# A change to a kernel

A Trainium2 kernel in raw Bass. Each change is traced through the code before it is run; then its result is given, and at the end why.

## The inputs

From the reference program:

~~~python
kernel_name = 'mk_lm_tower_d1_tok_ids768_r4_43e9fb'
~~~

The reference program's inputs, by name, type and shape:

~~~text
x: int32 [64, 128]
L0_tok_weight: float32 [50257, 192]
L0_attn_gate1: float32 []
L0_attn_in_proj_w: float32 [1030, 192]
L0_attn_conv_w: float32 [640, 4]
L0_attn_conv_b: float32 [640]
L0_attn_dt_bias: float32 [6]
L0_attn_A_log: float32 [6]
L0_attn_D: float32 [6]
L0_attn_norm_w: float32 [384]
L0_attn_out_proj_w: float32 [192, 384]
L0_ffn_Wsc: float32 [192, 4]
L0_ffn_bsc: float32 [4]
L0_ffn_W1c: float32 [4, 192, 768]
L0_ffn_b1c: float32 [4, 768]
L0_ffn_W2c: float32 [4, 768, 192]
L0_ffn_b2c: float32 [4, 192]
L0_ffn_Wsu: float32 [192, 4]
L0_ffn_bsu: float32 [4]
L0_ffn_W1u: float32 [4, 192, 768]
L0_ffn_b1u: float32 [4, 768]
L0_ffn_W2u: float32 [4, 768, 192]
L0_ffn_b2u: float32 [4, 192]
~~~

## The kernel

This version passes the check below. Parts that the changes do not touch are left out, as marked.

~~~python
from contextlib import ExitStack
import concourse.bass as bass
from concourse import mybir
F32 = mybir.dt.float32
I32 = mybir.dt.int32
BF16 = mybir.dt.bfloat16
ALU = mybir.AluOpType
ACT = mybir.ActivationFunctionType
AX = mybir.AxisListType
ds = bass.ds
P = 128
SEQS, L = 64, 128
NT = SEQS * L
D = 192
DB = D - P
GS = 4
NG = SEQS // GS
# ... lines 18 to 23 left out
F = 768
FC = F // P
FH = F // 2
# ... lines 27 to 42 stand in the diff
MAGIC = 12582912.0
QMAX, QEPS, LNEPS = 127.0, 1e-8, 1e-5
NO_SLOT = 40000.0
STEPS = dict(quant=4, clip=4, tap=10, dt0=1, soft=12, ssd=4, h1=2, pick1=1, pick2=11, find=6)
def wait(eng, sem, value):
    if not (isinstance(value, int) and value <= 0):
        eng.wait_ge(sem, value)
def wait_apart(eng, sem, value, marks):
    if not (isinstance(value, int) and value <= 0):
        eng.wait_ge(sem, value)
        if not isinstance(value, int):
            eng.sem_inc(marks, 1)
class Chain:
    def __init__(self, eng, sem, turn, steps):
        self.eng, self.sem, self.base, self.steps, self.n = eng, sem, turn * steps, steps, 0
    def __call__(self, ins, marks=None):
        self.n += 1
        ins.then_inc(self.sem, 1)
        if marks is None:
            self.eng.wait_ge(self.sem, self.base + self.n)
        else:
            wait_apart(self.eng, self.sem, self.base + self.n, marks)
    def end(self):
# ... lines 66 to 82 left out
def build(nc, A, out):
    with ExitStack() as ctx:
        def sb(name, shape, dt=F32, c=ctx):
            return c.enter_context(nc.sbuf_tensor(name, shape, dt))
        def sem(name):
            return ctx.enter_context(nc.semaphore(name))
        def bank(name):
            return ctx.enter_context(nc.psum_tensor(name, [P, 512], F32))
        hr_dram = nc.dram_tensor("hr_dram", [NT + P, 2 * D], F32, kind="Internal").ap()
        list_c = nc.dram_tensor("list_c", [NLIST, 1], I32, kind="Internal").ap()
        list_u = nc.dram_tensor("list_u", [NLIST, 1], I32, kind="Internal").ap()
        out_rows = out.rearrange("b l c -> (b l) c")
        ident = sb("ident", [P, P])
# ... lines 96 to 107 left out
        ohu = sb("ohu", [P, SEQS, NE])
        acc = sb("acc", [P, GS + 1, NE])
        w1a = sb("w1a", [P, NE * F])
# ... lines 111 to 122 stand in the diff
        cw, cb = sb("cw", [P, XT, TAPS], c=a), sb("cb", [P, XT], c=a)
        wo = sb("wo", [P, ZT, D], c=a)
        nw, dskip = sb("nw", [P, ZT], c=a), sb("dskip", [P, ZT], c=a)
# ... lines 126 to 163 left out
        w1a_u = sb("w1a_u", [P, NE * F])
        w1b_u = sb("w1b_u", [P, NE * FH])
        w2s_u = sb("w2s_u", [P, NE * FC * D])
        b1s_u, b2s_u = sb("b1s_u", [P, NE * FC]), sb("b2s_u", [P, NE * D])
        key, cmp_, eqk = sb("key", [P, NE, SEQS]), sb("cmp_", [P, NE, SEQS]), sb("eqk", [P, NE, SEQS])
        scn, tmp = sb("scn", [P, NE, SEQS]), sb("tmp", [P, NE, SEQS])
        thr, cand, tot, step, need = (sb(n, [P, NE]) for n in ("thr", "cand", "tot", "step", "need"))
        zero = sb("zero", [P, SEQS])
# ... lines 172 to 187 stand in the diff
        PFC, OUTC = 0, 128
        s_ids, s_wa, s_wc, s_wu, s_fill = sem("token_ids"), sem("weights_a"), sem("weights_c"), sem("weights_u"), sem("lists_filled")
        s_const, s_prep, s_pe_, s_sig = sem("constants"), sem("prepared"), sem("exp_a_log"), sem("exp_gate")
        s_idx = sem("gather_index")
        s_gath = [sem(f"gathered{p}") for p in range(2)]
        s_ve, s_rstd, s_xn, s_hx = sem("var1"), sem("rstd1_s"), sem("xn_s"), sem("hx_s")
        s_tr1, s_xt = sem("transposed1"), sem("xt_s")
        s_mm, s_ci, s_cv, s_xbc, s_z = sem("projected"), sem("conv_started"), sem("conv_done"), sem("xbc_s"), sem("z_s")
        s_zc = sem("z_copied")
        s_nm2, s_nr2 = sem("mean_times_rstd"), sem("shift2_s")
        s_dab, s_u, s_dt = sem("dt_abs"), sem("dt_exp"), sem("dt_s")
        s_side, s_sdc, s_sdt = sem("side_products"), sem("side_copied"), sem("side_transposed")
        s_sl, s_sg, s_e, s_cx, s_xd, s_m, s_yp, s_yd, s_y2 = (sem(n) for n in (
            "seg_left", "seg_sums", "decays", "cb_and_x", "xd_s", "mixed", "y_product", "y_read", "y_gated"))
        s_sq, s_ms, s_rs, s_o, s_h1, s_ve2, s_rstd2, s_xn2 = (sem(n) for n in (
            "y_squared", "mean_square", "rms", "out_product", "h1_s", "var2", "rstd2_s", "xn2_s"))
        s_tr2, s_x2t, s_d, s_el, s_oh, s_pf, s_dest = (sem(n) for n in (
            "transposed2", "x2t_s", "logits", "router_exp", "one_hot", "prefixes", "dest_s"))
        s_st = [sem(f"stored{p}") for p in range(2)]
        s_sc = [sem(f"listed{p}") for p in range(2)]
        c_pool = sem("pool_chain")
        ch = {n: sem(f"chain_{n}") for n in STEPS}
        s_cmp, s_cnt, s_tab, s_slot = sem("compared"), sem("counted"), sem("tiles_listed"), sem("slots_found")
        s_s4 = sem("slot_copied")
        s_su = [sem(f"listed_u{p}") for p in range(2)]
        s_dts, s_free = sem("dt_values"), sem("stage_a_done")
        marks_dve, marks_pe, marks_pool, marks_act, marks_sp = (
            sem(f"marks_{n}") for n in ("dve", "pe", "pool", "act", "sp"))
        c_setup, c_find = sem("chain_setup"), sem("chain_lists")
        block = ctx.enter_context(nc.Block())
# ... lines 218 to 240 stand in the diff
        def load_expert(eng, e, to, names, done):
            w1a_, w1b_, w2_ = to
            w1, w2 = (A[n] for n in names)
            eng.dma_start(w1a_[:, ds(e * F, F)], w1[ds(e, 1), 0:P, :].rearrange("e p f -> p (e f)")).then_inc(done, 16)
            for n in range(2):
                eng.dma_start(w1b_[n * DB:(n + 1) * DB, ds(e * FH, FH)],
# ... lines 247 to 270 stand in the diff
            for dst_, src in (
                (win_a[:, :], A["w_in"][0:P, :]), (win_b[:, :], A["w_in"][P:D, :]),
# ... lines 273 to 281 left out
            ):
                sp.dma_start(dst_, src).then_inc(s_wa, 16)
            sp.wait_ge(s_const, 1)
            sp.dma_start(list_u.rearrange("(p n) o -> p (n o)", p=P), fill[:, :]).then_inc(s_fill, 16)
            sp.dma_start(hr_dram[NT:NT + P, :], zrow[:, :]).then_inc(s_fill, 16)
            sp.wait_ge(s_xn, 1)
            load_biases(sp, (b1s, b2s), ("b1c", "b2c"), s_wc)
            for e in range(NE):
                load_expert(sp, e, (w1a, w1b, w2s), ("w1c", "w2c"), s_wc)
            def body(i, u):
                g = stages(i, u)[3]
                if g is not None:
# ... lines 294 to 301 stand in the diff
            def link(ins):
                chain[0] += 1
                ins.then_inc(c_pool, 1)
                pool.wait_ge(c_pool, chain[0])
# ... lines 306 to 318 left out
            for s_ in (s_oh, s_el, s_dest, s_x2t, s_d, *s_st):
                pool.sem_inc(s_, CREDIT)
# ... lines 321 to 323 left out
            def gather(g, u):
# ... lines 325 to 328 left out
                for j in range(GS):
                    nc.gpsimd.indirect_dma_start(
                        out=gath[:, p, j, :], out_offset=None, in_=A["table"][:, :],
                        in_offset=bass.IndirectOffsetOnAxis(ap=gidx[:, p, j:j + 1], axis=0)).then_inc(s_gath[p], 16)
            def body(i, u):
# ... lines 334 to 357 left out
                if g1 is not None:
                    wait_apart(pool, s_ve, g1 + 1, marks_pool)
                    nc.gpsimd.tensor_tensor(rstd1[:, u % 2, :], ve1[:, u % 2, :], neghalf[:, :], ALU.pow).then_inc(s_rstd, 1)
                    first = isinstance(g1, int) and g1 == 0
# ... lines 362 to 388 left out
                if g5 is not None:
                    p = u % 2
                    wait_apart(pool, s_dest, CREDIT + g5 + 1, marks_pool)
                    for j in range(GS):
                        nc.gpsimd.indirect_dma_start(
                            out=list_c[:, :], out_offset=bass.IndirectOffsetOnAxis(ap=desti[:, p, j:j + 1], axis=0),
                            in_=toki[:, p, j:j + 1], in_offset=None).then_inc(s_sc[p], 16)
            gather(0, 0)
            for p in range(2):
                half = slice(p * (P // 2), (p + 1) * (P // 2))
                nc.gpsimd.dma_start(list_c.rearrange("(p n) o -> p (n o)", p=P)[half, :], fill[half, :]).then_inc(s_sc[p], 16)
            for p in range(2):
                pool.wait_ge(s_sc[p], FILLED)
            pool.wait_ge(s_fill, 32)
            pipeline(pool, body)
            def list_dropped(i, p, half):
                g = 2 * i + p
                if half == 0:
                    wait_apart(pool, s_su[p], 64 * i, marks_pool)
                    nc.gpsimd.tensor_copy(slot4[:, p, :], slot_u[:, ds(GS * g, GS)])
                    nc.gpsimd.tensor_copy(tok4[:, p, :], tok[:, ds(GS * g, GS)]).then_inc(s_s4, 1)
                    wait_apart(pool, s_s4, g + 1, marks_pool)
                for j in range(GS // 2 * half, GS // 2 * (half + 1)):
                    nc.gpsimd.indirect_dma_start(
# ... lines 413 to 477 stand in the diff
            nc.scalar.activation(nega[:, :], nega[:, :], ACT.Exp).then_inc(s_pe_, 1)
            nc.scalar.activation(gate[:, :], gate[:, :], ACT.Exp, scale=-1.0).then_inc(s_sig, 1)
            def body(i, u):
# ... lines 481 to 511 left out
                def from_tp(g, k, half):
                    rows = (P, DB)[half]
# ... lines 514 to 561 left out
                if g4 is not None:
                    p = (u + 1) % 2
                    act.wait_ge(s_nr2, g4 + 1)
                    for j in range(GS):
                        last = nc.scalar.activation(hr[:, p, j, D:2 * D], hr[:, p, j, 0:D], ACT.Identity,
# ... lines 567 to 612 stand in the diff
            pe.wait_ge(s_const, 1)
            pe.wait_ge(s_wa, n_wa)
            pe.wait_ge(s_prep, 1)
            def body(i, u):
# ... lines 617 to 693 left out
                def out_product(q):
                    if g4 is None:
                        return
                    wait(pe, s_h1, 2 * g4 + q)
                    if q == 0:
                        pe.wait_ge(s_ms, g4 + 1)
                        wait(pe, s_dab, cap(g4 + 3))
                        if not (isinstance(g4, int) and g4 < 1):
                            pe.wait_ge(s_d, CREDIT + g4)
                    for j in range(2):
                        for c in range(ZT):
                            last = mmul(misc[:, OUTC + j * D:OUTC + (j + 1) * D],
                                        ybuf[:, (u + 1) % 2, c, (2 * q + j) * L:(2 * q + j + 1) * L],
                                        wo[:, c, :], start=(c == 0), stop=(c == ZT - 1))
                    last.then_inc(s_o, 1)
                def to_tp(g, k, half):
                    if g is None:
                        return
                    rows, c0 = (P, DB)[half], half * P
# ... lines 713 to 766 left out
                prefixes()
                y(3)
# ... lines 769 to 827 stand in the diff
            ts, tt, stt = v.tensor_scalar, v.tensor_tensor, v.scalar_tensor_tensor
            n_setup = [0]
            def link(ins):
                n_setup[0] += 1
                ins.then_inc(c_setup, 1)
                dve.wait_ge(c_setup, n_setup[0])
# ... lines 834 to 838 left out
            ts(nega[:, :], nega[:, :], -1.0, None, ALU.mult).then_inc(s_prep, 1)
# ... lines 840 to 1058 left out
            def link(ins):
                nf[0] += 1
                ins.then_inc(c_find, 1)
                dve.wait_ge(c_find, nf[0])
            dve.wait_ge(s_dest, CREDIT + NG)
            dve.sem_inc(s_cmp, 1)
            link(v.tensor_copy(trow[:, 0, :], iota[:, :]))
            dve.wait_ge(s_cnt, 1)
            def turn_table(m, counts):
                link(tt(lst[:, 0, :], counts, base_e[:, :], ALU.subtract))
                link(ts(lst[:, 1, :], lst[:, 0, :], float(TL - 1), 1.0 / TL, ALU.add, ALU.mult))
                link(ts(lst[:, 1, :], lst[:, 1, :], 0.5 - 0.5 / TL, MAGIC, ALU.subtract, ALU.add))
                link(ts(lst[:, 1, :], lst[:, 1, :], MAGIC, None, ALU.subtract))
                link(ts(lst[:, 1, 0:1], lst[:, 1, 0:1], 1.0, None, ALU.max))
                link(v.tensor_copy(lst[:, 2, 0:1], lst[:, 1, 0:1]))
# ... lines 1074 to 1080 stand in the diff
                    link(ts(r[:, 3, :], r[:, 0, :], lst[:, 2, e:e + 1], None, ALU.is_ge))
                    tt(r[:, 2, :], r[:, 2, :], r[:, 3, :], ALU.add)
                    link(stt(out=r[:, 1, :], in0=r[:, 3, :], scalar=lst[:, 3, e:e + 1], in1=r[:, 1, :],
# ... lines 1084 to 1111 stand in the diff
            confb = conf[:, :].unsqueeze(1).broadcast_to([P, NE, SEQS])
            eb = lambda t_: t_[:, :].unsqueeze(2).broadcast_to([P, NE, SEQS])
            link(tt(key[:, :, :], by_e(ohc), confb, ALU.mult))
            link(stt(out=key[:, :, :], in0=by_e(ohc), scalar=1.0, in1=key[:, :, :], op0=ALU.subtract, op1=ALU.add))
            cnt = lambda t_: t_[:, 0:NE * SEQS].rearrange("p (e b) -> p e b", e=NE)
            counts = cnt(misc)
            link(tt(cand[:, :], thr[:, :], step[:, :], ALU.add))
            tt(cnt(cnt_a), key[:, :, :], eb(cand), ALU.is_ge).then_inc(s_cmp, 1)
            def search(t):
                link = Chain(dve, ch["find"], t, STEPS["find"])
                dve.wait_ge(s_cnt, t + 2)
                link(v.tensor_reduce(tot[:, :], counts, AX.X, ALU.add))
                link(ts(tot[:, :], tot[:, :], float(CAP), None, ALU.is_ge))
                link(tt(tot[:, :], tot[:, :], step[:, :], ALU.mult))
                link(tt(thr[:, :], thr[:, :], tot[:, :], ALU.add))
                link(ts(step[:, :], step[:, :], 0.5, None, ALU.mult))
                link(tt(cand[:, :], thr[:, :], step[:, :], ALU.add))
                link.end()
                tt(cnt(cnt_a), key[:, :, :], eb(cand), ALU.is_ge).then_inc(s_cmp, 1)
            def above():
# ... lines 1132 to 1135 left out
            def at_threshold():
# ... lines 1137 to 1145 left out
            def dropped():
                dve.wait_ge(s_cnt, BITS + 4)
# ... lines 1148 to 1160 left out
                tt(cnt(cnt_a), scn[:, :, :], cmp_[:, :, :], ALU.subtract).then_inc(s_cmp, 1)
            def slots():
                dve.wait_ge(s_cnt, BITS + 5)
                link(tt(tmp[:, :, :], counts, cmp_[:, :, :], ALU.mult))
                link(v.tensor_reduce(slotf[:, :], tmp[:, :, :].rearrange("p e b -> p b e"), AX.X, ALU.add))
                link(ts(drop[:, :], drop[:, :], -NO_SLOT, NO_SLOT, ALU.mult, ALU.add))
# ... lines 1167 to 1211 stand in the diff
           L0_attn_A_log, L0_attn_D, L0_attn_norm_w, L0_attn_out_proj_w, L0_ffn_Wsc, L0_ffn_bsc, L0_ffn_W1c, L0_ffn_b1c,
           L0_ffn_W2c, L0_ffn_b2c, L0_ffn_Wsu, L0_ffn_bsu, L0_ffn_W1u, L0_ffn_b1u, L0_ffn_W2u, L0_ffn_b2u):
    import numpy as np
    import concourse.bacc as bacc
    from concourse.bass_utils import run_bass_kernel_spmd as run
    def rows(v):
# ... lines 1218 to 1221 left out
        return np.concatenate([block for _, block in parts], axis=1)
    def by_part(b):
        return np.asarray(b).reshape(NE * FC, P).T
    a = {
# ... lines 1226 to 1230 left out
        "w_dt": columns((R8, zeros((D, DTR))), (DTR, np.asarray(L0_attn_in_proj_w).T[:, PROJ - HEADS:]),
                        (DTR + HEADS, zeros((D, SW - DTR - HEADS)))),
        "w_sq": columns((R8, zeros((P, MSR))), (MSR, np.ones((P, 1), np.float32)), (DTR, zeros((P, SW - DTR)))),
        "side_c": np.stack([
            np.tile(np.concatenate([L0_ffn_bsc, L0_ffn_bsu, np.full(1, LNEPS, np.float32), L0_attn_dt_bias,
                                    zeros(SW - DTR - HEADS)]), GS),
# ... lines 1237 to 1243 stand in the diff
    }
    nc = bacc.Bacc("TRN2", target_bir_lowering=False, num_devices=1)
    arrays, args = {}, {}
# ... lines 1247 to 1254 left out
~~~

## The check

Each version is built for the chip and then run in the instruction-level simulator with its race detector on. The run must end, and the outputs must be finite and agree with the reference within bounds. A version can fail by a data race, a semaphore race, a deadlock, NaN or inf, wrong values, a read of memory that it has not written, or a refusal by the build. The simulator fills memory that was never written with NaN and refuses most reads of bytes that still belong to an earlier tile.

## Change 1, to the kernel above

~~~diff
--- before.py
+++ after.py
@@ -27,16 +27,18 @@
 NE = 4
 CAP = NT // NE
 LIST = NT
-NLIST = NE * LIST + P
+NLIST = NE * LIST + 2 * P
 DUMMY = NT
-UT = 4
+UT = 2
 TL = UT * P
-TT = (NT // TL + NE, (NT - CAP) // TL + NE)
-TS = NT // TL
+TT = tuple((n // TL + NE + 1) // 2 for n in (NT, NT - CAP))
+LEAST = (NT // (2 * TL), 1)
 BITS = 28
 R8, MSR, DTR = 0, 2 * NE, 2 * NE + 1
-SEARCH = BITS // UT
-LISTING = SEARCH + 2
+RANKS = 4
+PER = 3
+SEARCH = BITS // (2 * PER)
+LISTING = SEARCH + 3
 CREDIT = 1
 SW = 32
 FILLED = 16
@@ -111,12 +113,12 @@
         w1b = sb("w1b", [P, NE * FH])
         w2s = sb("w2s", [P, NE * FC * D])
         b1s, b2s = sb("b1s", [P, NE * FC]), sb("b2s", [P, NE * D])
-        turn_of = [sb(f"turn_of{m}", [1, 2, TT[m] + 1], I32) for m in range(2)]
+        turn_of = [sb(f"turn_of{m}", [1, 2, 2 * TT[m] + 2], I32) for m in range(2)]
         turns_n = [sb(f"turns_n{m}", [1, 1], I32) for m in range(2)]
         lst = sb("lst", [1, 4, NE])
-        trow = sb("trow", [1, 4, TT[0] + 1])
+        trow = sb("trow", [1, 4, 2 * TT[0] + 2])
         slot_u = sb("slot_u", [P, SEQS], I32)
-        iota = sb("iota", [1, TT[0] + 1])
+        iota = sb("iota", [1, 2 * TT[0] + 2])
         base_e = sb("base_e", [1, NE])
         a = ctx.enter_context(ExitStack())
         win_a, win_b = sb("win_a", [P, PROJ], c=a), sb("win_b", [DB, PROJ], c=a)
@@ -172,16 +174,15 @@
         drop = sb("drop", [P, SEQS])
         slotf = sb("slotf", [P, SEQS])
         slot4, tok4 = sb("slot4", [P, 2, GS], I32), sb("tok4", [P, 2, GS], I32)
-        ids = sb("ids", [P, UT, 1], I32)
-        xg = sb("xg", [P, UT, 2 * D])
-        og = sb("og", [P, UT, D])
-        w1a_t, w1b_t = sb("w1a_t", [P, F]), sb("w1b_t", [P, FH])
-        ids_s = sb("ids_s", [P, UT, 1], I32)
-        fx_a, fx_b = sb("fx_a", [P, 2, P]), sb("fx_b", [P, 2, P])
+        ids, ids_s = sb("ids", [P, 2, UT], I32), sb("ids_s", [P, 2, UT], I32)
+        xg = sb("xg", [P, 2, UT, 2 * D])
+        og = sb("og", [P, 2, UT, D])
+        w1a_t, w1b_t = sb("w1a_t", [P, 2, F]), sb("w1b_t", [P, 2, FH])
+        fx_a, fx_b = sb("fx_a", [P, TL]), sb("fx_b", [P, TL])
         NC = NE * SEQS + NE
         cnt_a, cnt_b, ones_b, lt_b = (sb(n, [P, w], BF16) for n, w in (("cnt_a", NC), ("cnt_b", NC), ("ones_b", P), ("lt_b", P)))
-        ht = sb("ht", [P, 2, F])
-        osb = sb("osb", [P, UT, D])
+        ht = sb("ht", [P, 2, FC, TL])
+        osb = sb("osb", [P, 2, UT, D])
         tp, mm0, mm1, sg0, sg1, cx, yb, misc = (bank(n) for n in ("tp", "mm0", "mm1", "sg0", "sg1", "cx", "yb", "misc"))
         mm = [mm0, mm1]
         hid, outp = ((mm0, mm1), (sg0, sg1)), (cx, yb)
@@ -218,23 +219,28 @@
         hr_by_seq = hr_dram[0:NT, :].rearrange("(b l) c -> l b c", l=L)
         n_wa = 16 * 18
         n_w = 16 * (2 + 4 * NE)
-        def of_both(name):
-            return [sem(f"{name}{m}") for m in range(2)]
-        f_w, f_c, f_t, f_x, f_m1, f_ge, f_m2, f_r, f_o = (of_both(n) for n in (
-            "turn_weights", "tile_ids_copied",
-            "tile_transposed", "tile_x", "tile_hidden_product", "tile_gelu", "tile_out_product", "tile_rest", "tile_out"))
-        f_id, f_g, f_s = ([[sem(f"{n}{m}_{u}") for u in range(UT)] for m in range(2)]
-                          for n in ("tile_ids", "tile_gathered", "tile_scattered"))
-        s_first = sem("first_mixture_done")
-        def turn(i, body):
-            for u in range(UT):
-                body(i, u, i * UT + u)
-        def turns(eng, m, body, start=1):
-            n = 2 + eng.value_load(turns_n[m][0:1, 0:1], min_val=0, max_val=TT[m] - 2)
+        f_w, f_t, f_x, f_m1, f_ge, f_m2, f_r, f_o = (sem(n) for n in (
+            "unit_weights", "unit_transposed", "unit_x", "unit_hidden_product", "unit_gelu", "tile_out_product",
+            "unit_rest", "tile_out"))
+        f_id, f_is, f_g, f_og, f_s = ([sem(f"{n}{v}") for v in range(2)] for n in (
+            "unit_ids", "unit_ids_kept", "unit_gathered", "unit_out_gathered", "unit_scattered"))
+        def turn_count(eng, m):
+            return LEAST[m] + eng.value_load(turns_n[m][0:1, 0:1], min_val=0, max_val=TT[m] - LEAST[m])
+        def turn(m, i, turn_, body):
+            for v in range(2):
+                body(m, i, v, turn_)
+        def turns(eng, m, start, before, body):
+            n = turn_count(eng, m)
             with eng.Fori(start, TT[m]) as i:
                 with eng.If(i < n):
-                    turn(i, body)
+                    turn(m, i, i if m == 0 else i + before, body)
             return n
+        def unit_back(m, i, v, before, lag):
+            if lag == 1 and v == 1:
+                return m, i, 0
+            if m == 1 and isinstance(i, int) and i == 0:
+                m, i = 0, before
+            return m, i - 1, (v - lag) % 2
         def load_biases(eng, to, names, done):
             for dst_, name in zip(to, names):
                 eng.dma_start(dst_[:, :], A[name]).then_inc(done, 16)
@@ -247,24 +253,37 @@
                               w1[ds(e, 1), P:D, n * FH:(n + 1) * FH].rearrange("e p f -> p (e f)")).then_inc(done, 16)
             eng.dma_start(w2_[:, ds(e * FC * D, FC * D)].rearrange("p (c n) -> p c n", c=FC),
                           w2[ds(e, 1), :, :].rearrange("e (c p) n -> p (e c) n", p=P)).then_inc(done, 16)
-        def experts_sp(sp, m):
-            sp.wait_ge(s_tab, m + 1)
-            if m == 0:
-                sp.wait_ge(s_fill, 32)
-                for p in range(2):
-                    sp.wait_ge(s_sc[p], FILLED + 64 * (NG // 2))
-            else:
-                for p in range(2):
-                    sp.wait_ge(s_su[p], 64 * (NG // 2))
-                sp.wait_ge(s_first, 1)
-            lists = (list_c, list_u)[m]
-            def body(i, u, t):
-                row = sp.value_load(turn_of[m][0:1, 0, ds(i, 1)], min_val=0, max_val=NLIST - TL)
-                wait_apart(sp, f_c[m], UT * (i - 1) + u + 1, marks_sp)
-                wait_apart(sp, f_g[m][u], 16 * (m + 1) * i, marks_sp)
-                sp.dma_start(ids[:, u, :], lists[ds(row + u * P, P), :]).then_inc(f_id[m][u], 16)
-            turn(0, body)
-            turns(sp, m, body)
+        def experts_sp(sp):
+            def lists_ready(m):
+                sp.wait_ge(s_tab, m + 1)
+                if m == 0:
+                    sp.wait_ge(s_fill, 32)
+                    for p in range(2):
+                        sp.wait_ge(s_sc[p], FILLED + 64 * (NG // 2))
+                else:
+                    for p in range(2):
+                        sp.wait_ge(s_su[p], 64 * (NG // 2))
+            def load_ids(to, m, i, v, done):
+                row = sp.value_load(turn_of[m][0:1, 0, ds(2 * i + v, 1)], min_val=0, max_val=NLIST - TL)
+                rows = (list_c, list_u)[m][ds(row, TL), :].rearrange("(p t) o -> p (t o)", t=UT)
+                sp.dma_start(to[:, v, :], rows).then_inc(done, 16)
+            before = [0]
+            def body(m, i, v, turn_):
+                wait_apart(sp, f_g[v], 16 * UT * turn_, marks_sp)
+                load_ids(ids, m, i, v, f_id[v])
+                if not (isinstance(turn_, int) and turn_ < 1):
+                    wait_apart(sp, f_s[v], 16 * UT * (turn_ - 1), marks_sp)
+                    bm, bi, bv = unit_back(m, i, v, before[0], 2)
+                    load_ids(ids_s, bm, bi, bv, f_is[v])
+            lists_ready(0)
+            turn(0, 0, 0, body)
+            before[0] = turns(sp, 0, 1, 0, body)
+            lists_ready(1)
+            turn(1, 0, before[0], body)
+            n = turns(sp, 1, 1, before[0], body)
+            for v in range(2):
+                wait_apart(sp, f_s[v], 16 * UT * (before[0] + n - 1), marks_sp)
+                load_ids(ids_s, 1, n - 1, v, f_is[v])
         @block.sync
         def _(sp):
             sp.dma_start(xids[:, 0:SEQS], A["x_t"]).then_inc(s_ids, 16)
@@ -294,8 +313,7 @@
                     sp.wait_ge(s_xn2, g + 1)
                     sp.dma_start(hr_by_seq[:, ds(GS * g, GS), :], hr[:, (u + 1) % 2, :, :]).then_inc(s_st[(u + 1) % 2], 16)
             pipeline(sp, body)
-            experts_sp(sp, 0)
-            experts_sp(sp, 1)
+            experts_sp(sp)
         @block.gpsimd
         def _(pool):
             chain = [0]
@@ -413,65 +431,79 @@
                         out=list_u[:, :], out_offset=bass.IndirectOffsetOnAxis(ap=slot4[:, p, j:j + 1], axis=0),
                         in_=tok4[:, p, j:j + 1], in_offset=None,
                         bounds_check=NE * LIST - 1, oob_is_err=False).then_inc(s_su[p], 16)
-            def experts(m):
-                def gather_tile(i, u, t):
-                    wait_apart(pool, f_id[m][u], 16 * (i + 1), marks_pool)
-                    wait_apart(pool, f_r[m], t - UT + 1, marks_pool)
-                    wait_apart(pool, f_t[m], t - UT + 1, marks_pool)
+            before = [0]
+            def gather_unit(m, i, v, turn_):
+                unit = 2 * turn_ + v
+                wait_apart(pool, f_id[v], 16 * (turn_ + 1), marks_pool)
+                if m == 0 or isinstance(i, int):
+                    wait_apart(pool, f_r, unit - 1, marks_pool)
+                wait_apart(pool, f_t, unit - 1, marks_pool)
+                for t in range(UT):
                     nc.gpsimd.indirect_dma_start(
-                        out=xg[:, u, :], out_offset=None, in_=hr_dram[:, :],
-                        in_offset=bass.IndirectOffsetOnAxis(ap=ids[:, u, :], axis=0)).then_inc(f_g[m][u], 16)
-                    if m == 1:
-                        nc.gpsimd.indirect_dma_start(
-                            out=og[:, u, :], out_offset=None, in_=out_rows,
-                            in_offset=bass.IndirectOffsetOnAxis(ap=ids[:, u, :], axis=0),
-                            bounds_check=NT - 1, oob_is_err=False).then_inc(f_g[m][u], 16)
-                def scatter_tile(u, t):
-                    wait_apart(pool, f_o[m], t + 1, marks_pool)
-                    wait_apart(pool, f_c[m], t + 1, marks_pool)
+                        out=xg[:, v, t, :], out_offset=None, in_=hr_dram[:, :],
+                        in_offset=bass.IndirectOffsetOnAxis(ap=ids[:, v, t:t + 1], axis=0)).then_inc(f_g[v], 16)
+            def gather_out(v, turn_):
+                wait_apart(pool, f_is[v], 16 * (turn_ + 1), marks_pool)
+                wait_apart(pool, f_r, 2 * turn_ + v - 1, marks_pool)
+                for t in range(UT):
                     nc.gpsimd.indirect_dma_start(
-                        out=out_rows, out_offset=bass.IndirectOffsetOnAxis(ap=ids_s[:, u, :], axis=0),
-                        in_=osb[:, u, :], in_offset=None, bounds_check=NT - 1, oob_is_err=False).then_inc(f_s[m][u], 16)
-                def keep_numbers(u, t, i):
-                    wait_apart(pool, f_s[m][u], 16 * i, marks_pool)
-                    nc.gpsimd.tensor_copy(ids_s[:, u, :], ids[:, u, :]).then_inc(f_c[m], 1)
-                def body(i, u, t, between=None):
-                    if not (isinstance(t, int) and t < 1):
-                        keep_numbers((u - 1) % UT, t - 1, i if u else i - 1)
-                    gather_tile(i, u, t)
-                    if between is not None:
-                        between()
-                    if not (isinstance(t, int) and t < UT):
-                        scatter_tile(u, t - UT)
-                def listing_turn(i):
-                    for u in range(UT):
-                        body(i, u, i * UT + u, lambda: list_dropped(i - LISTING, u // 2, u % 2))
-                turn(0, body)
-                turn(1, body)
-                if m == 0:
-                    with pool.Fori(2, LISTING) as i:
-                        turn(i, body)
-                    wait_apart(pool, s_slot, 1, marks_pool)
-                    listing_turn(LISTING)
-                    with pool.Fori(LISTING + 1, TS) as i:
-                        listing_turn(i)
-                    n = turns(pool, m, body, TS)
-                    for g in range(TS - LISTING, NG // 2):
-                        for k in range(4):
-                            list_dropped(g, k // 2, k % 2)
-                else:
-                    n = turns(pool, m, body, 2)
-                keep_numbers(UT - 1, UT * n - 1, n - 1)
-                for u in range(UT):
-                    scatter_tile(u, (n - 1) * UT + u)
-                for u in range(UT):
-                    wait_apart(pool, f_s[m][u], 16 * n, marks_pool)
+                        out=og[:, v, t, :], out_offset=None, in_=out_rows,
+                        in_offset=bass.IndirectOffsetOnAxis(ap=ids_s[:, v, t:t + 1], axis=0),
+                        bounds_check=NT - 1, oob_is_err=False).then_inc(f_og[v], 16)
+            def scatter_unit(v, turn_):
+                wait_apart(pool, f_is[v], 16 * (turn_ + 1), marks_pool)
+                for t in range(UT):
+                    wait_apart(pool, f_o, UT * (2 * turn_ + v) + t + 1, marks_pool)
+                    nc.gpsimd.indirect_dma_start(
+                        out=out_rows, out_offset=bass.IndirectOffsetOnAxis(ap=ids_s[:, v, t:t + 1], axis=0),
+                        in_=osb[:, v, t, :], in_offset=None, bounds_check=NT - 1, oob_is_err=False).then_inc(f_s[v], 16)
+            def common_landed():
+                for v in range(2):
+                    wait_apart(pool, f_s[v], 16 * UT * before[0], marks_pool)
+            def body(m, i, v, turn_, between=None):
+                gather_unit(m, i, v, turn_)
+                if between is not None:
+                    between()
+                back = turn_ - 2 + v
+                if not (isinstance(back, int) and back < 0):
+                    scatter_unit(1 - v, back)
+            def listing(m, i, v, turn_):
+                def both():
+                    for half in range(2):
+                        list_dropped(i - LISTING, v, half)
+                body(m, i, v, turn_, both)
             for p in range(2):
                 wait_apart(pool, s_st[p], CREDIT + 16 * (NG // 2), marks_pool)
-            experts(0)
-            pool.sem_inc(s_first, 1)
+            pool.wait_ge(s_tab, 1)
+            turn(0, 0, 0, body)
+            turn(0, 1, 1, body)
+            with pool.Fori(2, LISTING) as i:
+                turn(0, i, i, body)
+            wait_apart(pool, s_slot, 1, marks_pool)
+            turn(0, LISTING, LISTING, listing)
+            with pool.Fori(LISTING + 1, LISTING + NG // 2) as i:
+                turn(0, i, i, listing)
+            before[0] = turns(pool, 0, LISTING + NG // 2, 0, body)
             pool.wait_ge(s_tab, 2)
-            experts(1)
+            turn(1, 0, before[0], body)
+            n1 = turn_count(pool, 1)
+            with pool.Fori(1, TT[1]) as i:
+                with pool.If(i < n1):
+                    for v in range(2):
+                        gather_unit(1, i, v, i + before[0])
+                        scatter_unit(1 - v, i + before[0] - 2 + v)
+                        if v == 0:
+                            common_landed()
+                        gather_out(v, i + before[0] - 1)
+            n = before[0] + n1
+            scatter_unit(1, n - 2)
+            common_landed()
+            gather_out(0, n - 1)
+            scatter_unit(0, n - 1)
+            gather_out(1, n - 1)
+            scatter_unit(1, n - 1)
+            for v in range(2):
+                wait_apart(pool, f_s[v], 16 * UT * n, marks_pool)
         @block.scalar
         def _(act):
             act.wait_ge(s_wa, n_wa)
@@ -567,46 +599,42 @@
                                                     bias=nm2[:, j:j + 1], scale=rstd2[:, j:j + 1])
                     last.then_inc(s_xn2, 1)
             pipeline(act, body)
-            def experts(m):
+            before = [0]
+            def copy_x(unit):
+                act.wait_ge(f_t, unit + 1)
+                nc.scalar.copy(fx_a[:, :], tp[:, 0:TL])
+                for n in range(2):
+                    last = nc.scalar.copy(fx_b[n * DB:(n + 1) * DB, :], tp[0:DB, TL:2 * TL])
+                last.then_inc(f_x, 1)
+            def gelus(m, i, v, unit):
                 b1_ = (b1s, b1s_u)[m]
-                def copy_x(T, u):
-                    act.wait_ge(f_t[m], T + 1)
-                    wait(act, f_m1[m], T - 1)
-                    nc.scalar.copy(fx_a[:, u % 2, :], tp[:, 0:P])
-                    for n in range(2):
-                        last = nc.scalar.copy(fx_b[n * DB:(n + 1) * DB, u % 2, :], tp[0:DB, P:2 * P])
-                    last.then_inc(f_x[m], 1)
-                def gelus(T, u, e):
-                    wait(act, f_m2[m], T - 1)
-                    wait_apart(act, f_m1[m], T + 1, marks_act)
-                    for k in range(FC):
-                        c = k % 3
-                        last = nc.scalar.activation(ht[:, u % 2, k * P:(k + 1) * P], hid[u % 2][k // 3][:, c * P:(c + 1) * P],
+                e = act.value_load(turn_of[m][0:1, 1, ds(2 * i + v, 1)], min_val=0, max_val=NE - 1)
+                for step, chunks in enumerate(((0, 1, 3, 4), (2, 5))):
+                    wait_apart(act, f_m1, 2 * unit + step + 1, marks_act)
+                    for k in chunks:
+                        n, c = k // 3, k % 3
+                        last = nc.scalar.activation(ht[:, v, k, :], hid[n][c // 2][:, c % 2 * TL:(c % 2 + 1) * TL],
                                                     ACT.Gelu, bias=b1_[:, ds(e * FC + k, 1)])
-                    last.then_inc(f_ge[m], 1)
-                def body(i, u, t):
-                    if not (isinstance(t, int) and t == 0):
-                        e = act.value_load(turn_of[m][0:1, 1, ds(i if u else i - 1, 1)], min_val=0, max_val=NE - 1)
-                    copy_x(t, u)
-                    if not (isinstance(t, int) and t == 0):
-                        gelus(t - 1, (u - 1) % UT, e)
-                turn(0, body)
-                if m == 0:
-                    load_biases(act, (b1s_u, b2s_u), ("b1u", "b2u"), s_wu)
-                    with act.Fori(1, NE + 1) as i:
-                        turn(i, body)
-                        load_expert(act, i - 1, (w1a_u, w1b_u, w2s_u), ("w1u", "w2u"), s_wu)
-                n = turns(act, m, body, NE + 1 if m == 0 else 1)
-                e = act.value_load(turn_of[m][0:1, 1, ds(n - 1, 1)], min_val=0, max_val=NE - 1)
-                gelus(UT * n - 1, UT - 1, e)
+                    last.then_inc(f_ge, 1)
+            def body(m, i, v, turn_):
+                unit = 2 * turn_ + v
+                if not (isinstance(unit, int) and unit < 1):
+                    gelus(*unit_back(m, i, v, before[0], 1), unit - 1)
+                copy_x(unit)
             act.wait_ge(s_free, 1)
             act.wait_ge(s_tab, 1)
             act.wait_ge(s_wc, n_w)
-            experts(0)
+            turn(0, 0, 0, body)
+            load_biases(act, (b1s_u, b2s_u), ("b1u", "b2u"), s_wu)
+            with act.Fori(1, NE + 1) as i:
+                turn(0, i, i, body)
+                load_expert(act, i - 1, (w1a_u, w1b_u, w2s_u), ("w1u", "w2u"), s_wu)
+            before[0] = turns(act, 0, NE + 1, 0, body)
+            act.wait_ge(s_tab, 2)
             act.wait_ge(s_wu, n_w)
-            act.wait_ge(s_tab, 2)
-            act.wait_ge(s_first, 1)
-            experts(1)
+            turn(1, 0, before[0], body)
+            n = turns(act, 1, 1, before[0], body)
+            gelus(1, n - 1, 1, 2 * (before[0] + n) - 1)
         @block.tensor
         def _(pe):
             mmul = nc.tensor.matmul
@@ -769,59 +797,79 @@
             pipeline(pe, body)
             pe.wait_ge(s_cmp, 1)
             mmul(yb[:, 0:NE], ones[:, :], acc[:, 0, :], start=True, stop=True).then_inc(s_cnt, 1)
-            def experts(m):
-                w2_ = (w2s, w2s_u)[m]
-                def transpose_x(i, u, T):
-                    pe.wait_ge(f_g[m][u], 16 * (m + 1) * (i + 1))
-                    wait(pe, f_x[m], T)
-                    nc.tensor.transpose(tp[:, 0:P], xg[:, u, D:D + P], ident[:, :])
-                    nc.tensor.transpose(tp[0:DB, P:2 * P], xg[:, u, D + P:2 * D], ident[:, :]).then_inc(f_t[m], 1)
-                def hidden_product(i, u, T):
-                    if u == 0:
-                        pe.wait_ge(f_w[m], i + 1)
-                    pe.wait_ge(f_x[m], T + 1)
-                    wait(pe, f_ge[m], T - 1)
-                    for c in range(3):
+            before = [0]
+            def transpose_x(v, turn_):
+                pe.wait_ge(f_g[v], 16 * UT * (turn_ + 1))
+                for t in range(UT):
+                    nc.tensor.transpose(tp[:, t * P:(t + 1) * P], xg[:, v, t, D:D + P], ident[:, :])
+                    last = nc.tensor.transpose(tp[0:DB, TL + t * P:TL + (t + 1) * P], xg[:, v, t, D + P:2 * D], ident[:, :])
+                last.then_inc(f_t, 1)
+            def hidden_product(m, v, unit, between):
+                pe.wait_ge(f_w, unit + 1 + m)
+                pe.wait_ge(f_x, unit + 1)
+                for step, cs in enumerate(((0, 1), (2,))):
+                    wait(pe, f_ge, 2 * unit - 1 + step)
+                    for c in cs:
+                        o = [hid[n][c // 2][:, c % 2 * TL:(c % 2 + 1) * TL] for n in range(2)]
                         for n in range(2):
-                            mmul(hid[u % 2][n][:, c * P:(c + 1) * P], w1a_t[:, (3 * n + c) * P:(3 * n + c + 1) * P],
-                                 fx_a[:, u % 2, :], start=True, stop=False)
+                            mmul(o[n], w1a_t[:, v, (3 * n + c) * P:(3 * n + c + 1) * P], fx_a[:, :], start=True, stop=False)
                         for n in range(2):
                             r = slice(n * DB, (n + 1) * DB)
-                            last = mmul(hid[u % 2][n][:, c * P:(c + 1) * P], w1b_t[r, c * P:(c + 1) * P],
-                                        fx_b[r, u % 2, :], start=False, stop=True)
-                    last.then_inc(f_m1[m], 1)
-                def out_product(i, u, T):
-                    e = pe.value_load(turn_of[m][0:1, 1, ds(i, 1)], min_val=0, max_val=NE - 1)
-                    pe.wait_ge(f_ge[m], T + 1)
-                    wait(pe, f_o[m], T - 1)
+                            last = mmul(o[n], w1b_t[r, v, c * P:(c + 1) * P], fx_b[r, :], start=False, stop=True)
+                    last.then_inc(f_m1, 1)
+                    if step == 0:
+                        between()
+            def out_product(m, i, v, unit, between):
+                e = pe.value_load(turn_of[m][0:1, 1, ds(2 * i + v, 1)], min_val=0, max_val=NE - 1)
+                w2_ = (w2s, w2s_u)[m]
+                pe.wait_ge(f_ge, 2 * unit + 2)
+                for t in range(UT):
+                    wait(pe, f_o, UT * (unit - 1) + t + 1)
                     for k in range(FC):
-                        last = mmul(outp[u % 2][:, 0:D], ht[:, u % 2, k * P:(k + 1) * P],
+                        last = mmul(outp[t][:, 0:D], ht[:, v, k, t * P:(t + 1) * P],
                                     w2_[:, ds(e * (FC * D) + k * D, D)], start=(k == 0), stop=(k == FC - 1))
-                    last.then_inc(f_m2[m], 1)
-                    if m == 0:
-                        count(T)
-                def count(T):
-                    pe.wait_ge(s_cmp, T + 2)
-                    mmul(misc[:, 0:NC], ones_b[:, :], cnt_a[:, :], start=True, stop=False)
-                    mmul(misc[:, 0:NC], lt_b[:, :], cnt_b[:, :], start=False, stop=True).then_inc(s_cnt, 1)
-                def body(i, u, t):
-                    transpose_x(i, u, t)
-                    if not (isinstance(t, int) and t < 1):
-                        hidden_product(i if u else i - 1, (u - 1) % UT, t - 1)
-                    if not (isinstance(t, int) and t < 2):
-                        out_product(i if u > 1 else i - 1, (u - 2) % UT, t - 2)
-                turn(0, body)
-                n = turns(pe, m, body)
-                hidden_product(n - 1, UT - 1, UT * n - 1)
-                for u in (UT - 2, UT - 1):
-                    out_product(n - 1, u, UT * (n - 1) + u)
+                        if t == 0 and k == FC // 2 - 1:
+                            between()
+                    last.then_inc(f_m2, 1)
+            def count(n):
+                pe.wait_ge(s_cmp, n + 2)
+                mmul(misc[:, 0:NC], ones_b[:, :], cnt_a[:, :], start=True, stop=False)
+                mmul(misc[:, 0:NC], lt_b[:, :], cnt_b[:, :], start=False, stop=True).then_inc(s_cnt, 1)
+            def body(m, i, v, turn_, counts=(None, None, None)):
+                unit = 2 * turn_ + v
+                def counted(n):
+                    return lambda: None if counts[n] is None else count(counts[n])
+                if not (isinstance(unit, int) and unit < 1):
+                    bm, bi, bv = unit_back(m, i, v, before[0], 1)
+                    hidden_product(bm, bv, unit - 1, counted(0))
+                transpose_x(v, turn_)
+                if not (isinstance(unit, int) and unit < 2):
+                    bm, bi, bv = unit_back(m, i, v, before[0], 2)
+                    out_product(bm, bi, bv, unit - 2, counted(1))
+                else:
+                    counted(1)()
+                counted(2)()
+            def searching(m, i, v, turn_):
+                first = PER * (2 * i + v - 1)
+                body(m, i, v, turn_, [None if isinstance(n, int) and not 0 <= n < BITS + RANKS else n
+                                      for n in range(first, first + PER)] if isinstance(first, int)
+                     else [first + n for n in range(PER)])
             pe.wait_ge(s_wc, n_w)
             pe.wait_ge(s_tab, 1)
-            experts(0)
+            turn(0, 0, 0, searching)
+            turn(0, 1, 1, searching)
+            with pe.Fori(2, SEARCH + 1) as i:
+                turn(0, i, i, searching)
+            turn(0, SEARCH + 1, SEARCH + 1, searching)
+            before[0] = turns(pe, 0, SEARCH + 2, 0, body)
             pe.wait_ge(s_tab, 2)
             pe.wait_ge(s_wu, n_w)
-            pe.wait_ge(s_first, 1)
-            experts(1)
+            turn(1, 0, before[0], body)
+            n = turns(pe, 1, 1, before[0], body)
+            end = 2 * (before[0] + n)
+            hidden_product(1, 1, end - 1, lambda: None)
+            for v in range(2):
+                out_product(1, n - 1, v, end - 2 + v, lambda: None)
         @block.vector
         def _(dve):
             v = nc.vector
@@ -1074,7 +1122,7 @@
                 for e in range(1, NE):
                     link(tt(lst[:, 2, e:e + 1], lst[:, 2, e - 1:e], lst[:, 1, e:e + 1], ALU.add))
                 link(ts(lst[:, 3, :], lst[:, 1, :], -float(TL), float(LIST), ALU.mult, ALU.add))
-                r = trow[:, :, 0:TT[m] + 1]
+                r = trow[:, :, 0:2 * TT[m] + 2]
                 link(ts(r[:, 1, :], r[:, 0, :], float(TL), None, ALU.mult))
                 link(v.memset(r[:, 2, :], 0.0))
                 for e in range(NE - 1):
@@ -1084,28 +1132,32 @@
                              op0=ALU.mult, op1=ALU.add))
                 v.tensor_copy(turn_of[m][:, 0, :], r[:, 1, :])
                 v.tensor_copy(turn_of[m][:, 1, :], r[:, 2, :])
-                ts(turns_n[m][:, :], lst[:, 2, NE - 1:NE], 2.0, -2.0, ALU.max, ALU.add).then_inc(s_tab, 1)
+                link(ts(lst[:, 0, 0:1], lst[:, 2, NE - 1:NE], 1.0, 0.5, ALU.add, ALU.mult))
+                link(ts(lst[:, 0, 0:1], lst[:, 0, 0:1], 0.25, MAGIC, ALU.subtract, ALU.add))
+                ts(turns_n[m][:, :], lst[:, 0, 0:1], MAGIC, float(LEAST[m]), ALU.subtract, ALU.subtract).then_inc(s_tab, 1)
             turn_table(0, yb[0:1, 0:NE])
             for p in range(2):
                 dve.wait_ge(s_st[p], CREDIT + 16 * (NG // 2))
                 dve.wait_ge(s_sc[p], FILLED + 64 * (NG // 2))
             dve.wait_ge(s_gath[0], 64 * (NG // 2 + 1))
             dve.sem_inc(s_free, 1)
-            def turn_weights(m, i):
+            before = [0]
+            def unit_weights(m, i, v, unit):
                 w1a_, w1b_ = ((w1a, w1b), (w1a_u, w1b_u))[m]
-                e = dve.value_load(turn_of[m][0:1, 1, ds(i, 1)], min_val=0, max_val=NE - 1)
-                wait(dve, f_m1[m], UT * i)
-                v.tensor_copy(w1a_t[:, :], w1a_[:, ds(e * F, F)])
-                v.tensor_copy(w1b_t[:, :], w1b_[:, ds(e * FH, FH)]).then_inc(f_w[m], 1)
+                e = dve.value_load(turn_of[m][0:1, 1, ds(2 * i + v, 1)], min_val=0, max_val=NE - 1)
+                wait(dve, f_m1, 2 * (unit - 1))
+                v_ = nc.vector
+                v_.tensor_copy(w1a_t[:, v, :], w1a_[:, ds(e * F, F)])
+                v_.tensor_copy(w1b_t[:, v, :], w1b_[:, ds(e * FH, FH)]).then_inc(f_w, 1)
             dve.wait_ge(s_tab, 1)
             dve.wait_ge(s_wc, n_w)
-            turn_weights(0, 0)
+            unit_weights(0, 0, 0, 0)
             v.memset(cnt_a[:, :], 0.0)
             v.memset(cnt_b[:, :], 0.0)
             v.memset(ones_b[:, :], 1.0)
             v.tensor_copy(lt_b[:, :], lt[:, :])
             v.memset(zero[:, :], 0.0)
-            v.memset(og[:, :, :], 0.0)
+            v.memset(og[:, :, :, :], 0.0)
             link(v.memset(step[:, :], 1.0))
             link(v.memset(thr[:, :], 0.0))
             by_e = lambda t_: t_[:, :, :].rearrange("p b e -> p e b")
@@ -1167,45 +1219,57 @@
                 link(tt(slotf[:, :], slotf[:, :], drop[:, :], ALU.add))
                 v.tensor_copy(slot_u[:, :], slotf[:, :]).then_inc(s_slot, 1)
                 turn_table(1, misc[0:1, NE * SEQS:NC])
-                dve.sem_inc(s_cmp, 1)
-            def experts(m):
-                b2_ = (b2s, b2s_u)[m]
-                def body(i, u, t):
-                    rest = xg[:, u, 0:D] if m == 0 else og[:, u, :]
-                    e = dve.value_load(turn_of[m][0:1, 1, ds(i, 1)], min_val=0, max_val=NE - 1)
-                    dve.wait_ge(f_g[m][u], 16 * (m + 1) * (i + 1))
-                    wait(dve, f_s[m][u], 16 * i)
-                    tt(osb[:, u, :], rest, b2_[:, ds(e * D, D)], ALU.add).then_inc(f_r[m], 1)
-                    if u == 2:
-                        turn_weights(m, i + 1)
-                    dve.wait_ge(f_r[m], t + 1)
-                    dve.wait_ge(f_m2[m], t + 1)
-                    tt(osb[:, u, :], outp[u % 2][:, 0:D], osb[:, u, :], ALU.add).then_inc(f_o[m], 1)
-                def searching(i, u, t):
-                    body(i, u, t)
-                    search(t)
-                def ranking(i, u, t):
-                    body(i, u, t)
-                    (above, at_threshold, dropped, slots)[u]()
-                def passing(i, u, t):
-                    body(i, u, t)
-                    dve.sem_inc(s_cmp, 1)
-                if m == 1:
-                    turn_weights(1, 0)
+            def rest(m, i, v, turn_):
+                e = dve.value_load(turn_of[m][0:1, 1, ds(2 * i + v, 1)], min_val=0, max_val=NE - 1)
                 if m == 0:
-                    turn(0, searching)
-                    with dve.Fori(1, SEARCH) as i:
-                        turn(i, searching)
-                    turn(SEARCH, ranking)
-                    turns(dve, m, passing, SEARCH + 1)
+                    dve.wait_ge(f_g[v], 16 * UT * (turn_ + 1))
                 else:
-                    turn(0, body)
-                    turns(dve, m, body)
-            experts(0)
+                    dve.wait_ge(f_og[v], 16 * UT * (i + 1))
+                wait(dve, f_s[v], 16 * UT * turn_)
+                tt(osb[:, v, :, :], xg[:, v, :, 0:D] if m == 0 else og[:, v, :, :],
+                   (b2s, b2s_u)[m][:, ds(e * D, D)].unsqueeze(1).broadcast_to([P, UT, D]), ALU.add).then_inc(f_r, 1)
+            def finish_tiles(v, unit):
+                dve.wait_ge(f_r, unit + 1)
+                for t in range(UT):
+                    dve.wait_ge(f_m2, UT * unit + t + 1)
+                    tt(osb[:, v, t, :], outp[t][:, 0:D], osb[:, v, t, :], ALU.add).then_inc(f_o, 1)
+            def search_step(n):
+                if not isinstance(n, int) or n < BITS:
+                    search(n)
+                elif n < BITS + RANKS:
+                    (above, at_threshold, dropped, slots)[n - BITS]()
+            def common(m, i, v, turn_, first=None):
+                unit = 2 * turn_ + v
+                if first is not None:
+                    search_step(first)
+                rest(m, i, v, turn_)
+                unit_weights(m, i if v == 0 else i + 1, 1 - v, unit + 1)
+                if first is not None:
+                    search_step(first + 1)
+                if not (isinstance(unit, int) and unit < 1):
+                    finish_tiles(1 - v, unit - 1)
+                if first is not None:
+                    search_step(first + 2)
+            def searching(m, i, v, turn_):
+                common(m, i, v, turn_, PER * (2 * i + v))
+            def unique(m, i, v, turn_):
+                unit = 2 * turn_ + v
+                if v == 0 and isinstance(i, int):
+                    unit_weights(m, i, v, unit)
+                unit_weights(m, i if v == 0 else i + 1, 1 - v, unit + 1)
+                finish_tiles(1 - v, unit - 1)
+                rest(m, i, v, turn_)
+            turn(0, 0, 0, searching)
+            with dve.Fori(1, SEARCH) as i:
+                turn(0, i, i, searching)
+            turn(0, SEARCH, SEARCH, searching)
+            turn(0, SEARCH + 1, SEARCH + 1, searching)
+            before[0] = turns(dve, 0, SEARCH + 2, 0, common)
             dve.wait_ge(s_tab, 2)
             dve.wait_ge(s_wu, n_w)
-            dve.wait_ge(s_first, 1)
-            experts(1)
+            turn(1, 0, before[0], unique)
+            n = turns(dve, 1, 1, before[0], unique)
+            finish_tiles(1, 2 * (before[0] + n) - 1)
 _INS = ["x_t", "table", "w_in", "conv_w", "conv_b", "a_log", "d_skip", "norm_w", "gate", "w_out",
         "w_route", "w_dt", "w_sq", "side_c", "w4", "iota", "base_e", "w1c", "w2c", "b1c", "b2c", "w1u", "w2u", "b1u", "b2u"]
 def kernel(x, L0_tok_weight, L0_attn_gate1, L0_attn_in_proj_w, L0_attn_conv_w, L0_attn_conv_b, L0_attn_dt_bias,
@@ -1237,7 +1301,7 @@
             np.tile(np.concatenate([np.ones(MSR, np.float32), np.full(1, 1.0 / INNER, np.float32),
                                     np.ones(SW - DTR, np.float32)]), GS)], axis=1),
         "w4": np.broadcast_to(np.arange(NE, 0, -1, dtype=np.float32), (P, NE)),
-        "iota": np.arange(TT[0] + 1, dtype=np.float32).reshape(1, TT[0] + 1),
+        "iota": np.arange(2 * TT[0] + 2, dtype=np.float32).reshape(1, 2 * TT[0] + 2),
         "base_e": (np.arange(NE) * LIST).astype(np.float32).reshape(1, NE),
         "w1c": L0_ffn_W1c, "w2c": L0_ffn_W2c, "b1c": by_part(L0_ffn_b1c), "b2c": rows(L0_ffn_b2c),
         "w1u": L0_ffn_W1u, "w2u": L0_ffn_W2u, "b1u": by_part(L0_ffn_b1u), "b2u": rows(L0_ffn_b2u),
~~~

### Trace

1. Hunks in order.
- Constants: UT=2, TL=256, TT=(18,14), LEAST=(16,1), SEARCH=4, LISTING=7, NLIST=33024.
- `turn_of` widths 38 and 30; `trow`, `iota` 38.
- Tiles: `ids`, `ids_s` [P,2,2]; `xg`, `og`, `osb` per half v; `w1a_t`, `w1b_t` doubled; `fx_a`, `fx_b` [P,256], single; `ht` [P,2,6,256].
- Semaphores shared by both mixtures; new `f_is`, `f_og`; `f_c`, `s_first` gone.
- SP loads `ids` and `ids_s`. Pool gathers and scatters per unit. ACT: gelus in two steps, then `copy_x`. PE: `hidden_product`, `transpose_x`, `out_product`, three counts per unit. DVE: `turns_n`, `unit_weights`, `rest`, `finish_tiles`. Host `iota`.

2. SBUF growth per partition: `w1a_t` +3072, `w1b_t` +1536, `ht` 6144 to 12288, +6144; `xg`, `og`, `osb`, `fx_*` keep their size; the rest under 1 KiB. About 11.5 KiB. The stage-a allocations are left out, so no total can be formed. Semaphores fall from 43 to 18.

3. Turn table. Turns = round((units+1)/2 − 0.25): 32 units give 16.25→16, 33 give 16.75→17. Mixture 0 has 32..35 units, n0 in 16..18. Mixture 1 `turns_n` = turns−1 ≥ 0. DVE reads index 2(i+1) ≤ 36 < 38. A spare unit 35 has row ≤ 35·256 + 3·8192 − 256·(units of experts 0..2); with 35 units the last expert has at most 32, so that subtracts at least 3 units: 32768 = NLIST−TL. In bounds. Pool's fixed loops reach LISTING+8 = 15 ≤ 16, with `list_dropped` i = 0..7, so all NG groups.

4. Count handshake. PE `first = 3(unit−1)`, n in 0..31; DVE steps 3·unit.. . `count(n)` needs s_cmp ≥ n+2; `search(t)` needs s_cnt ≥ t+2, i.e. count(t). PE body u issues counts 3u−3..3u−1; DVE body u runs searches 3u..3u+2. So search(3u) needs PE body u+1, first count, inside `hidden_product(u)` after step 0. That needs f_w ≥ u+1: `unit_weights(u)`, issued in DVE body u−1. Available. search(3u+1) needs count 3u+1 inside `out_product(u−1)` at t=0, which waits `f_o ≥ 2(u−2)+1`, from `finish_tiles(u−2)` in DVE body u−1. Available. `transpose_x(u+1)` before it needs the gather of u+1, which waits `f_r ≥ u`, `rest(u−1)`, done earlier. `finish_tiles(u−1)` then needs f_m2 up to 2u, which PE gives in the same `out_product`; t=1 waits f_o ≥ 2u−2, also from body u−1. For u=0: search(1) needs PE body 1's `counted(1)()` in the else branch. No cycle there. PE's Fori turns 2..4 cover counts 9..26; turn 5 gives 27..31 and drops 32. DVE Fori 1..3 covers 6..23, turn 4 24..29, turn 5 30, 31. `slots` waits BITS+5 = 33 = 1+32 counts. Matches. `above` and `at_threshold` are left out.

5. Pool wait on `s_slot` before turn 7: `slots` runs in DVE body 10, needing PE body 11, gather of unit 11 (turn 5). Pool has issued it. Pool body u scatters unit u−3 (v=0: half 1, turn−2; v=1: half 0, turn−1), needing `ids_s`: SP loads it in turn+1 after `f_g[v] ≥ 32·turn_` and `f_s[v] ≥ 32(turn_−1)`. Unit 0's scatter sits in Pool body 3; SP loads at turn 1, v=0, after gather 0. No cycle. DVE `rest(u)` waits f_s[v] ≥ 32·turn, scatter of u−2, in Pool body u+1 after gather u+1 (needs f_r ≥ u, f_t ≥ u) and f_o of u−2 (DVE body u−1). Satisfiable.

6. PSUM `tp`. The removed wait was `wait(pe, f_x[m], T)`. `transpose_x(u)` follows `hidden_product(u−1)`, which waits f_x ≥ u: `copy_x(u−1)` done. Closed. `fx_*` overwrite: `copy_x(u)` waits f_t ≥ u+1; also `gelus(u−1)` just before waited f_m1 ≥ 2u, both steps of `hidden_product(u−1)`. Closed by that wait.

7. Banks `hid`. c=0,1 go to hid[n][0] (mm0, sg0), c=2 to hid[n][1] (mm1, sg1). Step 0 waits f_ge ≥ 2u−1 (gelu step 0 of u−1 read mm0, sg0); step 1 waits 2u. ACT step 0 reads mm0/sg0 while PE writes mm1/sg1: distinct banks. Each c group ends before the next `start=True` in the bank, which clears bits, not data. The two row-half matmuls go to different banks (n). N=256 fits.

8. `ht[:, v]` overwrite. The removed wait was `wait(act, f_m2[m], T - 1)`. `gelus(u)` writes `ht[:, v]`, last read by `out_product(u−2)` in PE body u. `gelus(u)` waits f_m1 ≥ 2u+1, posted in PE body u+1, after it. The Trainium skill page "TensorE: Matmul & The Clock Gate" states matmuls start and end in program order, so that increment covers the reads. Tail: `hidden_product(end−1)` follows `out_product(end−3)`. Closed.

9. `outp[t]`: `out_product(u)` waits f_o ≥ 2(u−1)+t+1, the previous read of that bank. `finish_tiles` waits f_r and f_m2. `w1a_t[:, v]`: waits f_m1 ≥ 2(u−1), unit u−2 done. Fine in mixture 0.

10. Boundary, B = n0, units 2B.. . DVE's last `common` (v=1) writes weights for a spare mixture-0 unit into slot 0 as unit 2B, f_w = 2B+1. `unique` rewrites slot 0, f_w = 2B+2; PE waits `unit + 1 + m` = 2B+2. Matches; `hidden_product(2B−1)` has bm=0, wait 2B. Two DVE writes to slot 0 on one FIFO queue, with semaphore waits between. `unit_back` with before: (0, B−1, ...) correct.

11. Mixture 1 liveness. DVE `unique(2B)`: `finish_tiles(2B−1)`, then `rest` waits f_og[0] ≥ 32. Pool issues `gather_out(0, B)` in loop i=1, v=0, after gather 2B+2 and scatter 2B−1. Gather 2B+1 (int i) waits f_r ≥ 2B, `rest(2B−1)`, done. Gather 2B+2 skips the f_r wait and waits f_t ≥ 2B+1. `finish_tiles(2B−1)` needs PE body 2B+1: `hidden_product(2B)` weights present, gather 2B+1 present. `common_landed` needs scatters 2B−2 (body 2B+1) and 2B−1, both issued. Middle: `rest(u)` needs Pool position u+2, whose scatter u−1 needs `finish_tiles(u−1)`, issued just before `rest(u)`; that needs PE body u+1, `out_product(u−1)` waiting f_o of u−2. Weights u+1 are written earlier in `unique(u)`, with wait f_m1 ≥ 2u from PE body u, which needs nothing later. Live.

12. Does `xg` stay safe without the f_r wait? Gather 2B+2 overwrites slot 0, read by mixture-1 PE only (f_t). Slot 1 at 2B+1 kept the f_r wait. Closed. `og[:, v]`: f_r ≥ u−1. `ids_s` reload at turn+1 waits the scatter of the old turn, which follows `finish_tiles`, hence `rest`, hence f_og. Ordered.

13. DRAM `out_rows` in mixture 1: `gather_out(u)` reads `out_rows` while scatter u−1 is in flight. Rows are distinct tokens; the closing fact is that each dropped token holds one list slot and dummies exceed `bounds_check`. Mixture-0 writes are ordered by `common_landed`. Tail: `scatter_unit(1, n−2)` is unit end−3; final f_s = 32n per half. SP's tail load gives f_is = 16n. Counts agree.

14. Semaphore counting: f_s[v], f_g[v] have two DMAs in flight, waited only at multiples of 32, and the next pair is held by `rest`/f_t. Ordered.

15. Weighing. No certain fault is found. Open risks: SBUF space (about 11.5 KiB more, total unknown) and registers for the added dynamic values. The riskiest new access is the `ht[:, v]` overwrite, closed by `wait_apart(act, f_m1, 2 * unit + step + 1, marks_act)`. The version is forecast to pass.

Verdict before the run: it passes the check (chance of passing: 62 in 100).

### Result

The version failed with a data race.

~~~text
RaceCondition: Single-core race (core 0)
WRITE(w1a_t) without proper synchronization with prior op WRITE(w1a_t) which is DVE instruction #2267, but this WRITE is only synchronized with DVE instructions through #2265.
Prior Instruction I-10211 : DVE TensorCopy out=[dt.float32@w1a_t_set:[[1536, 128], [1, 768]]] in=[dt.float32@w1a_set:R[DVE_tmp_10216][[3072, 128], [1, 768]]] 
Current Instruction I-10258 : DVE TensorCopy out=[dt.float32@w1a_t_set:[[1536, 128], [1, 768]]] in=[dt.float32@w1a_u_set:R[DVE_tmp_10263][[3072, 128], [1, 768]]] 
~~~

## Trying a fix

The message names two DVE copies into the same half of `w1a_t`: the earlier reads `w1a`, the later `w1a_u`. DVE is synchronised through #2265, not #2267. With B the number of common turns, the last `common` body (v=1) calls `unit_weights` for unit 2B, and raises `f_w` to 2B+1. `unique` at i=0, v=0 then fills slot 0 again. Its wait, `f_m1` at least 2(2B-1), proves only that unit 2B-2's product has ended; PE never reads the spare weights, so nothing orders the two writes. The line that sets this off is `unit_weights(m, i, v, unit)` in `unique`; queue order is no completion. A repair can wait for the spare pair there, the only place that fills a slot twice; elsewhere `f_m1` covers a PE read that waited for the weights.

~~~diff
--- before.py
+++ after.py
@@ -1256,4 +1256,5 @@
                 unit = 2 * turn_ + v
                 if v == 0 and isinstance(i, int):
+                    dve.wait_ge(f_w, unit + 1)
                     unit_weights(m, i, v, unit)
                 unit_weights(m, i if v == 0 else i + 1, 1 - v, unit + 1)
~~~

Units 0 to 2B have each raised `f_w` once, so the wait for `unit + 1` = 2B+1 is met by the spare `w1b_t` copy, which follows the `w1a_t` copy on DVE. Both overwrites are then ordered. The rewrite still gives 2B+2, which PE expects. No deadlock arises, since DVE issued those copies itself, and no space is added. The main risk is a second fault in mixture 1, which the stop at its start hid. Chance of passing: 77 in 100.

The patched version passed the check.

The run confirms that `dve.wait_ge(f_w, unit + 1)` ends the race, and the feared second fault in mixture 1 did not show; the patched version was not run on a chip. The patch cures the fault. It gives up only the freedom to start the refill before the spare `w1b_t` copy ends, and keeps the rest of the change. Skipping the spare fill in the last common turn would be another place to mend.

## Why change 1 failed

The case turns on one rule, shown by the detector's report: a second DVE write to the same bytes needs a wait or an explicit drain that covers the first.

In the original kernel, each `turn_weights` after the first came behind a wait on `f_m1[m]` or `s_first`, both of which lie downstream of the previous copy.

The Trainium skill page "VectorE: DVE Perf Modes" gives measured staleness for a read-after-write between two consecutive DVE ops, and says that one intervening DVE op removes it. The pair here is a write after a write, with the `w1b_t` copy and the additions of `finish_tiles` in between. Harm on a chip is not settled.

The trace in hindsight. Step 10 named the exact pair and dismissed it: "Two DVE writes to slot 0 on one FIFO queue, with semaphore waits between." It treated queue order as completion order, and did not ask what those waits cover.

The `f_m2` wait in `finish_tiles` shows the gap. It follows PE's `f_w` wait in `hidden_product(2B−1)`, but that one asks only for 2B, one short of the spare fill. Step 9's "unit u−2 done" does not reach this extra write either.

Step 15's "No certain fault is found" and its choice of `ht` as the riskiest access follow from that miss. The counts in step 2 (43 to 18 semaphores, the growth of each tile) and step 4 (33 counts) recount correctly. Step 2's total, repeated in step 15 as about 11.5 KiB, is nearer 11.1 KiB: 10752 bytes for `w1a_t`, `w1b_t` and `ht`, and 580 for the tables.

To carry over. When a pipeline prefetches by compute copies of one engine into a buffer slot that is rewritten by that engine without being consumed, as here at a phase boundary, check that an explicit drain stands between the two writes, or that some wait before the second write depends, directly or through other engines, on an increment made by the first write or by a later compute instruction of its engine. For two such DVE writes the race detector does not accept queue order alone, nor waits whose chain of increments stops short of the first write.
